# A change to a kernel

A Trainium2 kernel in raw Bass. Each change is traced through the code before it is run; then its result is given, and at the end why.

## The inputs

The reference program's inputs, by name, type and shape:

~~~text
x: float32 [8, 256, 256]
ctx_512: float32 [8, 1601, 64]
L0_xattn_Wq: float32 [2048, 256]
L0_xattn_w_kc_q: float32 [16, 128, 192]
L0_xattn_w_kc_kv: float32 [16, 128, 64]
L0_xattn_W_qr: float32 [16, 192, 64]
L0_xattn_W_kr: float32 [16, 64, 64]
L0_xattn_Wo: float32 [256, 2048]
L0_ffn_W_r: float32 [256, 1]
L0_ffn_b_r: float32 [1]
L0_ffn_W1: float32 [256, 1024]
L0_ffn_b1: float32 [1024]
L0_ffn_W2: float32 [1024, 256]
L0_ffn_b2: float32 [256]
L0_ffn_position_ids: int32 [4, 512]
L0_ffn_cache_position: int32 [512]
L1_xattn_Wq: float32 [256, 256]
L1_xattn_Wkv_expand: float32 [512, 64]
L1_xattn_Wout: float32 [256, 256]
L1_ffn_Wg: float32 [256, 8]
L1_ffn_W1: float32 [8, 256, 352]
L1_ffn_W3: float32 [8, 256, 352]
L1_ffn_W2: float32 [8, 352, 256]
L1_ffn_sw1: float32 [256, 352]
L1_ffn_sw3: float32 [256, 352]
L1_ffn_sw2: float32 [352, 256]
~~~

## The kernel

This version passes the check below. Parts that the changes do not touch are left out, as marked.

~~~python
from contextlib import ExitStack
import numpy as np
import concourse.bass as bass
from concourse import mybir
ALU = mybir.AluOpType
ACT = mybir.ActivationFunctionType
F32 = mybir.dt.float32
F16 = mybir.dt.float16
BF16 = mybir.dt.bfloat16
U32 = mybir.dt.uint32
I32 = mybir.dt.int32
AX = mybir.AxisListType
P = 128
BF_NP = mybir.dt.np(BF16)
B, S, D = 8, 256, 256
L = 1601
ST = S // P
NT = B * ST
DK = D // P
H0, K0, DC, DCQ, R0 = 16, 128, 64, 192, 64
LT = -(-L // P)
# ... lines 22 to 36 left out
def new_semaphore(nc, name):
# ... lines 38 to 57 left out
def phase_prepare(nc, ctx, t, keep):
    def sb(name, shape, dt=F32):
        return ctx.enter_context(nc.sbuf_tensor(name, shape, dt))
    def sem(name):
        return new_semaphore(nc, name)
# ... lines 63 to 104 left out
    in_x = [sem(f"in_x{j}") for j in range(2)]
# ... lines 106 to 130 left out
    with nc.Block() as block:
        @block.sync
        def _(sp):
# ... lines 134 to 150 left out
            for j in range(2):
                tiles = slice(j * NT // 2, (j + 1) * NT // 2)
                sp.dma_start(x[:, tiles], xs[:, tiles]).then_inc(in_x[j], 16)
# ... lines 154 to 176 left out
            sp.dma_start(keep["w2s"][:, 0:4 * P], wqk[:, 0:4 * P]).then_inc(keep["in_wA"], 16)
            sp.dma_start(keep["w2s"][:, 4 * P:6 * P], wqk[:, 4 * P:6 * P]).then_inc(keep["in_wR"], 16)
# ... lines 179 to 182 left out
            sp.wait_ge(keep["in_wA"], 16)
            sp.wait_ge(keep["in_wR"], 16)
# ... lines 185 to 292 left out
        def _(act):
            act.wait_ge(consts, 3)
            for h in range(H0):
# ... lines 296 to 300 left out
                nc.scalar.activation(w2[:, h, :], psA[h % 4][:, 0:DK * DCQ], ACT.Copy).then_inc(a_done, 1)
# ... lines 302 to 310 left out
            def split(h):
                for out, rows in pieces(h, 0):
                    nc.scalar.activation(out, rows, ACT.Copy, scale=w_scale[:, h:h + 1]).then_inc(w_high, 1)
# ... lines 314 to 317 left out
            for g in range(H0 // 2):
                n = A_RT + g
                act.wait_ge(a_full, n + 1)
                nc.scalar.activation(rT[:, 2 * g:2 * g + 2, :].rearrange("r h c -> r (h c)"),
                                     psA[n % 4][0:R0, :], ACT.Copy).then_inc(a_done, 1)
# ... lines 323 to 328 left out
            for g in range(N_M):
# ... lines 330 to 337 left out
                nc.scalar.activation(m[:, 2 * g:2 * g + 2, :, :].rearrange("p h e d -> p (h e d)"),
                                     psD[n % 4][0:HALF, 0:4 * DC], ACT.Copy).then_inc(m_done, 1)
            for g in range(H0 // 2):
                n = A_WOT + g
                act.wait_ge(a_full, n + 1)
                nc.scalar.activation(woT[:, 2 * g:2 * g + 2, :].rearrange("k h e -> k (h e)"),
                                     psA[n % 4][:, :], ACT.Copy).then_inc(a_done, 1)
# ... lines 345 to 352 left out
            for g in range(N_VO):
                n = D_VO + g
                act.wait_ge(d_full, n + 1)
                nc.scalar.activation(wvo[:, 2 * g:2 * g + 2, :].rearrange("p g e -> p (g e)"),
                                     psD[n % 4][:, :], ACT.Copy).then_inc(vo_done, 1)
        @block.vector
        def _(dve):
# ... lines 360 to 390 left out
            for j in range(NT):
                if j % (NT // 2) == 0:
                    dve.wait_ge(in_x[j // (NT // 2)], 16)
# ... lines 394 to 447 left out
def load_heads(queue, t, keep, b):
    for s in range(ST):
        queue.dma_start(keep["acc"][b % 2][:, s],
                        t["acc_scr"][b * H0 + 1:(b + 1) * H0 + 1, :, s, :].rearrange("h p d -> p h d")
                        ).then_inc(keep["in_acc"][b % 2], 16)
def scale_heads(compute, keep, b, s):
    rows = keep["acc"][b % 2][:, s]
    compute.tensor_tensor(rows, rows,
                          keep["rec"][:, b * H0 + 1:(b + 1) * H0 + 1, s:s + 1].broadcast_to([P, H0, DC]),
                          ALU.mult).then_inc(keep["cs_ready"], 1)
def phase_attention0(nc, ctx, t, keep):
    def sb(name, shape, dt=F32):
        return ctx.enter_context(nc.sbuf_tensor(name, shape, dt))
    def sem(name):
        return new_semaphore(nc, name)
    QL = L // 4
    CHUNKS = [(0, QL), (QL, QL), (2 * QL, QL), (3 * QL, L - 3 * QL)]
    PASSES = 2 * len(CHUNKS)
    SPARE = L - 3 * QL
    AHEAD = 4
# ... lines 468 to 475 left out
    in_tab, in_wA, in_wR, in_m, in_xb = (keep[name] for name in ("in_tab", "in_wA", "in_wR", "in_m", "in_xb"))
# ... lines 477 to 493 left out
    W = 2 * DC + 1
    acc = [sb(f"c_acc{i}", [P, ST, W]) for i in range(2)]
# ... lines 496 to 498 left out
    psV = ctx.enter_context(nc.psum_tensor("c_psV", [P, 512], F32))
# ... lines 500 to 510 left out
    mx_full, mx_done, mx_joined, mcol_done = sem("mx_full"), sem("mx_done"), sem("mx_joined"), sem("mcol_done")
    shift_full, shift_done = sem("shift_full"), sem("shift_done")
    s_full, exp_done = sem("s_full"), sem("exp_done")
    rest_done = sem("rest_done")
    pv_done = sem("pv_done")
    pv_drained = sem("pv_drained")
    sent = [sem(f"sent{i}") for i in range(2)]
    zeroed, filled = sem("c_zeroed"), sem("kk2_filled")
    acc_zeroed, summed, inverted = sem("acc_zeroed"), sem("summed"), sem("inverted")
    v_ones, v_high, v_low = sem("v_ones"), sem("v_high"), sem("v_low")
    kt_full, k1_done = sem("kt_full"), sem("k1_done")
    in_kk = [sem(f"in_kk{g}") for g in range(4)]
    in_v = [sem(f"in_v{g}") for g in range(4)]
    in_kkm = [sem(f"in_kkm{c}") for c in range(len(CHUNKS))]
    N = B * H0
# ... lines 526 to 531 left out
    def refill_maxima(queue, b, c):
        c0, w = CHUNKS[c]
        queue.dma_start(kkm[:, c0:c0 + w], KK1[:, bass.ds(b * L + c0, w)]).then_inc(in_kkm[c], 16)
    def refill_scores(queue, b, g):
        c0, c1 = GROUPS[g][0] * P, min(GROUPS[g][1] * P, L)
        for part, rows in ((kk1, slice(0, P)), (kk2, slice(DC, P))):
            queue.dma_start(part[rows, c0:c1], KK1[rows, bass.ds(b * L + c0, c1 - c0)]).then_inc(in_kk[g], 16)
    def refill_values(queue, b, g):
        lo, hi = GROUPS[g]
        queue.dma_start(vb[:, lo:hi, :], V[:, bass.ds(b, 1), lo:hi, :].rearrange("p o t w -> p (o t) w")
                     ).then_inc(in_v[g], 16)
    with nc.Block() as block:
        @block.sync
        def _(sp):
            def load_wA(p):
                sp.dma_start(w2s[:, 0:4 * P], t["w2_scr"][p % NP0, :, 0:4 * P]).then_inc(in_wA, 16)
            def load_wR(p):
                sp.dma_start(w2s[:, 4 * P:6 * P], t["w2_scr"][p % NP0, :, 4 * P:6 * P]).then_inc(in_wR, 16)
            def load_m(p):
                sp.dma_start(ms[:], t["m_scr"][p % NP0].rearrange("p (a b) -> p a b", a=3)).then_inc(in_m, 16)
# ... lines 552 to 565 left out
            for c in range(2, len(CHUNKS)):
# ... lines 567 to 585 left out
            sp.sem_inc(sent[0], 16)
            def step(n, p, u, last=None, x=None):
# ... lines 588 to 602 left out
                if last is not None and u == 1:
                    sp.wait_ge(mx_full, PASSES * (n + 2) + 2)
# ... lines 605 to 608 left out
                if last is not None and u == 3:
                    sp.wait_ge(pv_done, 4 * n + 5)
                    refill_values(sp, last, 0)
                    sp.wait_ge(pv_done, 4 * n + 6)
                    refill_values(sp, last, 1)
                if last is not None and u == 1:
                    sp.wait_ge(mx_full, PASSES * (n + 2) + 4)
                    refill_maxima(sp, last, 1)
                if last is not None and u == 1:
                    sp.wait_ge(mx_full, PASSES * (n + 2) + 6)
# ... lines 619 to 622 left out
                if last is not None and u == 3:
                    sp.wait_ge(pv_done, 4 * n + 7)
                    refill_values(sp, last, 2)
                sp.wait_ge(summed, 2 * n + 2)
                sp.dma_start(t["acc_scr"][n], acc[(u + 1) % 2][:, :, DC:2 * DC]).then_inc(sent[(u + 1) % 2], 16)
                if last is not None and u == 1:
                    sp.wait_ge(mx_full, PASSES * (n + 2) + 8)
                    refill_maxima(sp, last, 3)
# ... lines 631 to 644 stand in the diff
                sp.wait_ge(sent[u], 16 + 16 * H0)
            sp.dma_start(keep["wvo"], keep["wvo_made"][:]).then_inc(keep["in_wvo"], 16)
# ... lines 647 to 666 stand in the diff
                for c in range(DK):
                    for i, (w, x) in enumerate(((0, 0), (0, 1), (1, 0))):
                        if maxima_of is not None and c == DK - 1 and i == 2:
                            pe.wait_ge(mcol_done, 2 * maxima_of + 2)
# ... lines 671 to 673 left out
            def q_first(p, e, out, maxima_of=None):
                if e == 0:
                    pe.wait_ge(in_xb, 32 * (p // NP0) + 32)
                    pe.wait_ge(in_wA, 16 * (p + 1))
# ... lines 678 to 680 left out
            def q_second(p, maxima_of=None):
                pe.wait_ge(in_wR, 16 * (p + 1))
                pe.wait_ge(turnA, 3 * p + 3)
                if not isinstance(p, int) or p > 0:
# ... lines 685 to 687 left out
            def q_lat_high(p):
                pe.wait_ge(rh_done, 2 * p + 2)
                pe.wait_ge(in_m, 16 * (p + 1))
                for e in range(3):
                    for part in range(2):
                        pe.matmul(psQ[:, S:2 * S], msp[:, e, part, :], ropedH[:, e, :],
                                  start=(e == 0 and part == 0), stop=False, skip_group_check=True)
            def q_lat_low(p):
                pe.wait_ge(rl_done, 2 * p + 2)
                for e in range(3):
                    mm = pe.matmul(psQ[:, S:2 * S], msp[:, e, 0, :], ropedL[:, e, :],
                                   start=False, stop=(e == 2), skip_group_check=True)
                mm.then_inc(qk_full, 1)
            def maxima(n, p, k, slot):
                c, st = divmod(k, ST)
                if k == 0:
                    pe.wait_ge(qh_done, 4 * p + 4)
                if k == 1 and not (isinstance(n, int) and n == 0):
                    pe.wait_ge(shift_done, n)
                if not (isinstance(n, int) and n == 0 and k < ST):
                    pe.wait_ge(mx_done, PASSES * n + k - 1)
                c0, w = CHUNKS[c]
                pe.matmul(psM[:, st, 0:w], q1[slot][:, st * P:(st + 1) * P], kkm[:, c0:c0 + w],
                          start=True, stop=True).then_inc(mx_full, 1)
            def shift(n):
                pe.transpose(shiftT, mrow[:], ident16[:]).then_inc(shift_full, 1)
            def scores(n, g, slot, part=None):
                lo, hi = GROUPS[g]
                k0, k1 = part or (0, 2 * (hi - lo))
                if k0 == 0:
                    pe.wait_ge(exp_done, 4 * n + g + 1)
                for k in range(k0, k1):
                    one, i = divmod(k, hi - lo)
                    src, mov = ((kk1, q1), (kk2, q2))[one]
                    r = P if lo + i < LT - 1 else LLAST
                    mm = pe.matmul(psS[g % 2][0:r, i * S:(i + 1) * S],
                                   src[:, (lo + i) * P:(lo + i) * P + r], mov[slot][:, :],
                                   start=(one == 0 and i % 2 == 0), stop=(one == 1), skip_group_check=True)
                if k1 == 2 * (hi - lo):
                    mm.then_inc(s_full, 1)
            def values(n, g, part=None):
                lo, hi = GROUPS[g]
                t0, t1 = part or (0, hi - lo)
                if g == 0:
                    pe.wait_ge(pv_drained, n + 1)
                if t0 == 0:
                    pe.wait_ge(rest_done, 4 * n + g + 1)
                high = prob[g][:].bitcast(BF16).rearrange("p (c t) -> p c t", t=2)[:, :, 1]
                for i in range(lo + t0, lo + t1):
                    r = P if i < LT - 1 else LLAST
                    for st in range(ST):
                        c0 = (i - lo) * S + st * P
                        pe.matmul(psV[:, st * W:(st + 1) * W], high[0:r, c0:c0 + P],
                                  vb[0:r, i, :],
                                  start=(i == 0 and st == 0), stop=False, skip_group_check=True)
                        mm = pe.matmul(psV[:, st * W + DC:(st + 1) * W], rest[g][0:r, c0:c0 + P],
                                       vb[0:r, i, DC:W],
                                       start=False, stop=(i == LT - 1), skip_group_check=True)
                if lo + t1 == hi:
                    mm.then_inc(pv_done, 1)
# ... lines 748 to 757 left out
            pe.sem_inc(pv_done, 4)
# ... lines 759 to 766 left out
            q_lat_high(0)
            q_lat_low(0)
            turn_keys(4)
            turn_keys(5)
            for c in range(len(CHUNKS)):
                pe.wait_ge(in_kkm[c], 16)
            maxima(0, 0, 0, 0)
            maxima(0, 0, 1, 0)
# ... lines 775 to 778 left out
            maxima(0, 0, 2, 0)
            turn_keys(6)
            maxima(0, 0, 3, 0)
            turn_keys(7)
            maxima(0, 0, 4, 0)
            turn_keys(8)
            maxima(0, 0, 5, 0)
            turn_keys(9)
            maxima(0, 0, 6, 0)
            turn_keys(10)
            maxima(0, 0, 7, 0)
# ... lines 790 to 793 left out
            pe.wait_ge(mcol_done, 2)
            shift(0)
            maxima(1, 0, 0, 1)
            turn_keys(14)
            turn_keys(15)
            maxima(1, 0, 1, 1)
            pe.wait_ge(filled, 2)
            for g in range(4):
                pe.wait_ge(in_kk[g], 32)
                pe.wait_ge(in_v[g], 16)
            pe.wait_ge(k1_done, 14)
            scores(0, 0, 0)
            maxima(1, 0, 2, 1)
            maxima(1, 0, 3, 1)
            q_first(2, 0, psV)
            q_first(2, 1, psV)
            q_lat_high(1)
            maxima(1, 0, 4, 1)
            pe.wait_ge(k1_done, 16)
            scores(0, 1, 0)
            q_lat_low(1)
            maxima(1, 0, 5, 1)
            maxima(1, 0, 6, 1)
# ... lines 817 to 823 stand in the diff
                    p2 = (AHEAD // 2) * j + (u + 2) // 2
                    s1, s2 = (u + 1) % AHEAD, (u + 2) % AHEAD
                    scores(n, 2, u, (6, 8))
                    scores(n, 3, u)
# ... lines 828 to 840 stand in the diff
                        q_second(p, maxima_of=n + 1)
                        shift(n + 1)
                    values(n, 0, (2, 4))
                    scores(n + 1, 0, s1, (0, 4))
                    values(n, 1, (0, 2))
                    maxima(n + 2, p2, 1, s2)
                    scores(n + 1, 0, s1, (4, 8))
                    maxima(n + 2, p2, 2, s2)
                    values(n, 1, (2, 4))
                    maxima(n + 2, p2, 3, s2)
                    scores(n + 1, 1, s1, (0, 2))
                    values(n, 2, (0, 1))
                    if u % 2 == 1:
                        pe.wait_ge(turnA, 3 * p + 6)
                    maxima(n + 2, p2, 4, s2)
                    scores(n + 1, 1, s1, (2, 6))
                    maxima(n + 2, p2, 5, s2)
                    scores(n + 1, 1, s1, (6, 8))
                    values(n, 2, (1, 4))
                    maxima(n + 2, p2, 6, s2)
# ... lines 861 to 866 stand in the diff
                act.wait_ge(ready, p + 1)
                if not isinstance(p, int) or p > 0:
                    act.wait_ge(qk_full, p)
                nc.scalar.activation(ropedH[:, blocks, :], roped[:, blocks, :], ACT.Copy).then_inc(rh_done, 1)
            def q_high(p, slot):
                act.wait_ge(qk_full, p + 1)
                for u in range(2):
                    rows = slice(u * DC, (u + 1) * DC)
                    nc.scalar.activation(q1[slot + u][rows, :], psQ[rows, S:2 * S], ACT.Copy,
                                         scale=1.0 / M_UP).then_inc(qh_done, 1)
            def q_other(p, slot):
                act.wait_ge(qh_done, 4 * p + 2)
                for u in range(2):
                    rows, other = slice(u * DC, (u + 1) * DC), slice((1 - u) * DC, (2 - u) * DC)
                    nc.scalar.activation(q1[slot + u][other, :], q1[slot + u][rows, :], ACT.Copy).then_inc(qh_done, 1)
            def shift_copy(n, slot):
                act.wait_ge(shift_full, n + 1)
                for st in range(ST):
                    last = nc.scalar.activation(q2[slot][0:2 * SHIFT_ROWS, st * P:(st + 1) * P],
                                                shiftT[st * 2 * SHIFT_ROWS:(st + 1) * 2 * SHIFT_ROWS, :], ACT.Copy)
                last.then_inc(shift_done, 1)
            def exp(n, g, slot):
                lo, hi = GROUPS[g]
# ... lines 890 to 896 stand in the diff
            def v_top(b):
                nc.scalar.activation(V[:, b, :, DC:2 * DC], kv[:, b], ACT.Copy, scale=kscale[:, 0:1]
                                     ).then_inc(v_high, 1)
            def keys_copy(n):
# ... lines 901 to 903 left out
                nc.scalar.activation(KK1[:, b * L + lo * P:b * L + lo * P + w], psK[n % 4][:, 0:w],
                                     ACT.Copy).then_inc(k1_done, 1)
            act.sem_inc(exp_done, 2)
            act.sem_inc(pv_drained, 1)
# ... lines 908 to 929 left out
            shift_copy(0, 0)
            keys_copy(14)
            keys_copy(15)
            rope_high(1, slice(2, 3), ropedR)
            exp(0, 0, 0)
# ... lines 935 to 949 stand in the diff
                    exp(n + 1, 0, (u + 1) % AHEAD)
                    if u % 2 == 1:
                        q_other(p, u - 1)
                    else:
                        rope_high(p, slice(0, 2), ropedA)
                    exp(n + 1, 1, (u + 1) % AHEAD)
                    act.wait_ge(pv_done, 4 * n + 8)
                    act.wait_ge(sent[u % 2], 16 * (2 * j + u // 2) + 16)
                    nc.scalar.activation(acc[u % 2][:].rearrange("p s w -> p (s w)"), psV[:, 0:ST * W],
# ... lines 959 to 964 stand in the diff
                dve.wait_ge(qA_full, p + 1)
                for e in range(2):
                    nc.vector.tensor_tensor(ropeB[:, 1 - e, :], src[:, e * S:(e + 1) * S],
                                            tabB[:, e * S:(e + 1) * S], ALU.mult).then_inc(turnA, 1)
            def cos_first(src):
                nc.vector.tensor_tensor(ropeA[:], src[:, 0:2 * S], tabA[:, 0:2 * S], ALU.mult).then_inc(turnA, 1)
            def add_first(p):
                dve.wait_ge(turnA, 3 * p + 3)
                if not isinstance(p, int) or p > 0:
# ... lines 974 to 985 left out
            def add_second(p):
                dve.wait_ge(turnR, 3 * p + 3)
                if not isinstance(p, int) or p > 0:
# ... lines 989 to 993 left out
                    rows = slice(u * DC, (u + 1) * DC)
                    nc.vector.scalar_tensor_tensor(out=q2[slot + u][DC:P, :], in0=psQ[rows, S:2 * S],
                                                   scalar=1.0 / M_UP, in1=q1[slot + u][rows, :],
                                                   op0=ALU.mult, op1=ALU.subtract).then_inc(ql_done, 1)
# ... lines 998 to 1004 stand in the diff
                                        ALU.max).then_inc(mx_done, 1)
            def scale_of(n, slot):
                nc.vector.tensor_scalar(exp_scale[slot][:], keep["qk_scale"][:, bass.ds(head(n), 1)], 1.0, None,
                                        ALU.mult).then_inc(mx_joined, 1)
            def join(n):
                dve.wait_ge(mx_done, PASSES * (n + 1))
                nc.vector.tensor_reduce(mx, mxp[:], AX.X, ALU.max).then_inc(mx_joined, 1)
                dve.wait_ge(mx_joined, 2 * n + 2)
                if not isinstance(n, int) or n > 0:
                    dve.wait_ge(shift_full, n)
                m = mx.unsqueeze(2).broadcast_to([P, ST, SHIFT_ROWS])
                nc.vector.tensor_scalar(mcol[:, :, 0:SHIFT_ROWS], m, -SHIFT_MUL, None,
                                        ALU.mult).then_inc(mcol_done, 1)
                dve.wait_ge(mcol_done, 2 * n + 1)
                nc.vector.scalar_tensor_tensor(out=mcol[:, :, SHIFT_ROWS:2 * SHIFT_ROWS], in0=m,
                                               scalar=-SHIFT_MUL, in1=mcol[:, :, 0:SHIFT_ROWS],
                                               op0=ALU.mult, op1=ALU.subtract).then_inc(mcol_done, 1)
# ... lines 1022 to 1026 left out
            for slot in range(AHEAD):
# ... lines 1028 to 1030 left out
            dve.wait_ge(zeroed, AHEAD + 1)
# ... lines 1032 to 1043 left out
            reduce_max(0, 0)
            reduce_max(0, 1)
# ... lines 1046 to 1048 left out
            reduce_max(0, 2)
            reduce_max(0, 3)
            v_rest(5)
            reduce_max(0, 4)
            reduce_max(0, 5)
            v_rest(6)
            reduce_max(0, 6)
            reduce_max(0, 7)
            v_rest(7)
            scale_of(0, 0)
            join(0)
            scale_of(1, 1)
            turn_second(1)
            cos_second(1)
            add_second(1)
            for k in range(PASSES):
                reduce_max(1, k)
                if k == 5:
# ... lines 1067 to 1073 stand in the diff
                    join(n + 1)
                    if u % 2 == 1:
                        turn_first(p + 1, ahead_q)
                        cos_first(ahead_q)
                    reduce_max(n + 2, 0)
# ... lines 1079 to 1083 left out
                    for k in range(1, 4):
                        reduce_max(n + 2, k)
                    if u % 2 == 0:
                        add_first(p)
                    reduce_max(n + 2, 4)
                    if u % 2 == 0:
                        add_second(p)
                    reduce_max(n + 2, 5)
# ... lines 1092 to 1104 stand in the diff
                lo, hi = GROUPS[g]
                r, w = P if hi < LT else LLAST, (hi - lo) * S
                pool.wait_ge(exp_done, 4 * n + g + 3)
                pool.wait_ge(in_v[g], 16 * (n // H0) + 16)
                high = prob[g][:].bitcast(BF16).rearrange("p (c t) -> p c t", t=2)[:, :, 1]
                nc.gpsimd.tensor_tensor(rest[g][0:r, 0:w], prob[g][0:r, 0:w], high[0:r, 0:w],
                                        ALU.subtract).then_inc(rest_done, 1)
            def rope_low(p, blocks, count):
                pool.wait_ge(rh_done, 2 * p + count)
                if not isinstance(p, int) or p > 0:
# ... lines 1115 to 1117 left out
            def total(n, i):
                pool.wait_ge(pv_drained, n + 1)
                nc.gpsimd.tensor_tensor(acc[i][:, :, DC:2 * DC], acc[i][:, :, DC:2 * DC], acc[i][:, :, 0:DC],
                                        ALU.add).then_inc(summed, 1)
                nc.gpsimd.tensor_copy(keep["rec"][:, bass.ds(n, 1), :].rearrange("p o s -> p (o s)"),
                                      acc[i][:, :, 2 * DC]).then_inc(summed, 1)
# ... lines 1124 to 1128 left out
            nc.gpsimd.memset(acc[1][:], 0.0).then_inc(acc_zeroed, 1)
            for p in range(2):
                rope_low(p, slice(0, 2), 1)
                rope_low(p, slice(2, 3), 2)
# ... lines 1133 to 1139 stand in the diff
                    rest_of(n, 2)
                    rest_of(n, 3)
                    total(n, (u + 1) % 2)
                    rest_of(n + 1, 0)
                    if u % 2 == 0:
# ... lines 1145 to 1150 stand in the diff
    def __init__(self, nc, ctx, keep, x, xn, xT, tag, banks):
        def sb(name, shape, dt=F32):
            return ctx.enter_context(nc.sbuf_tensor(tag + name, shape, dt))
        def sem(name):
            return new_semaphore(nc, tag + name)
# ... lines 1156 to 1213 left out
    def scalar_columns(self, act):
        nc = self.nc
        for g in range(NT // 2):
            act.wait_ge(self.full, g + 1)
            nc.scalar.activation(self.xT[:, :, 256 * g:256 * (g + 1)],
                                 self.banks[g % len(self.banks)][:].rearrange("p (c s) -> p c s", c=DK),
                                 ACT.Copy).then_inc(self.done, 1)
CAP = 64
# ... lines 1222 to 1227 left out
def phase_project0_ffn0(nc, ctx, t, keep, ahead, x, xn):
    def sb(name, shape, dt=F32):
        return ctx.enter_context(nc.sbuf_tensor("e_" + name, shape, dt))
    def sem(name):
        return new_semaphore(nc, "e_" + name)
    G = H0 // 2
    acc, wvo, ident = keep["acc"], keep["wvo"], keep["ident"]
# ... lines 1235 to 1266 left out
    in_acc, cs_ready = keep["in_acc"], keep["cs_ready"]
    in_c, in_x, in_w = sem("in_c"), sem("in_x"), sem("in_w")
# ... lines 1269 to 1277 left out
    def scale_batch(engine, compute, b):
        engine.wait_ge(in_acc[b % 2], 32 * (b // 2) + 32)
        for s in range(ST):
            scale_heads(compute, keep, b, s)
    def pair(tile, b):
        return tile[:, ST * b:ST * b + ST]
# ... lines 1284 to 1295 stand in the diff
                if b == 2:
                    sp.dma_start(b1[:], t["L0_ffn_b1"].rearrange("(f p) -> p f", p=P),
                                 allow_slow_non_contiguous=True).then_inc(in_w, 16)
                    sp.dma_start(b2[:], t["L0_ffn_b2"].partition_broadcast(P)).then_inc(in_w, 16)
# ... lines 1300 to 1320 left out
        def _(dve):
# ... lines 1322 to 1328 left out
            def add_rows(b):
                if b == 0:
                    dve.wait_ge(in_x, 16)
# ... lines 1332 to 1392 left out
                                        pair(slot, b).unsqueeze(2).broadcast_to([P, ST, P]),
                                        iota[:].unsqueeze(1).broadcast_to([P, ST, P]),
                                        ALU.is_equal).then_inc(pick_ready, 1)
            nc.vector.memset(eps[:], EPS).then_inc(eps_made, 1)
# ... lines 1397 to 1409 stand in the diff
                    choose(b - 1)
                statistics(b)
                raw_logits(b)
                logits(b)
# ... lines 1414 to 1434 left out
        def _(pe):
            def turn(b):
                for s in range(ST):
                    pe.wait_ge(cs_ready, ST * b + s + 1)
                    for half in range(2):
                        if b > 0:
                            pe.wait_ge(t_done, 4 * (b - 1) + 2 * s + half + 1)
                        for g in range(4):
                            h = 2 * (4 * half + g)
                            mm = pe.transpose(psT[2 * s + half][:, g * P:(g + 1) * P],
                                              acc[b % 2][:, s, h:h + 2, :].rearrange("p h d -> p (h d)"), ident)
# ... lines 1446 to 1538 left out
        def _(act):
# ... lines 1540 to 1559 left out
            for k in range(SEL_T - 1):
                act.wait_ge(g_full, k + 1)
                nc.scalar.activation(xgT[:, :, k * P:(k + 1) * P],
                                     ps[k][:, 0:DK * P].rearrange("p (c s) -> p c s", c=DK),
                                     ACT.Copy).then_inc(g_done, 1)
            for g in range(NT // 4):
                act.wait_ge(pt_full, g + 1)
                nc.scalar.activation(pickT[:, 4 * g:4 * g + 4, :].rearrange("p j c -> p (j c)"), ps[4 + g][:],
                                     ACT.Copy).then_inc(pt_done, 1)
# ... lines 1569 to 1576 left out
NH = P // HD
# ... lines 1578 to 1580 left out
def phase_qkv1(nc, ctx, keep, ahead, x, xn, xT, qT, kT, v):
    def sb(name, shape, dt=F32):
        return ctx.enter_context(nc.sbuf_tensor("f_" + name, shape, dt))
    def sem(name):
        return new_semaphore(nc, "f_" + name)
# ... lines 1586 to 1602 left out
    with nc.Block() as block:
# ... lines 1604 to 1681 left out
        def _(act):
            def keys(n):
# ... lines 1684 to 1687 left out
                nc.scalar.activation(out[:, i], psA[2 * (n // 2 % 2) + i][:].rearrange("p (j s) -> p j s", s=P),
                                     ACT.Copy).then_inc(k_done, 1)
            act.wait_ge(w_full, 1)
            nc.scalar.activation(wkvT[:], psA[0][:], ACT.Copy).then_inc(w_done, 1)
            for g in range(2):
                act.wait_ge(w_full, 2 + g)
                nc.scalar.activation(cT[:, g * 512:(g + 1) * 512], psA[1 + g][:], ACT.Copy).then_inc(w_done, 1)
            act.wait_ge(w_full, 4)
            nc.scalar.activation(wqT[:].rearrange("p c e -> p (c e)"), psA[3][:], ACT.Copy).then_inc(w_done, 1)
# ... lines 1697 to 1700 left out
            for n in range(4):
                act.wait_ge(v_full, 2 * n + 1)
                nc.scalar.activation(v[:, 4 * n:4 * n + 3:2, :], psA[2 * (n % 2)][:].rearrange(
                    "p (u e) -> p u e", u=2), ACT.Copy).then_inc(even_done, 1)
                act.wait_ge(v_full, 2 * n + 2)
                nc.scalar.activation(v[:, 4 * n + 1:4 * n + 4:2, :], psA[2 * (n % 2) + 1][:].rearrange(
                    "p (u e) -> p u e", u=2), ACT.Copy).then_inc(odd_done, 1)
            norm.scalar_columns(act)
            act.wait_ge(wo_full, 1)
            nc.scalar.activation(woT[:].rearrange("p c e -> p (c e)"), psA[0][:], ACT.Copy).then_inc(wo_done, 1)
# ... lines 1711 to 1745 left out
def phase_attention1(nc, ctx, t, keep, ahead, early, last, x, xn, xT, qT, kT, v):
    def sb(name, shape, dt=F32):
        return ctx.enter_context(nc.sbuf_tensor("g_" + name, shape, dt))
    def sem(name):
        return new_semaphore(nc, "g_" + name)
# ... lines 1751 to 1757 left out
    rec = sb("rec", [P, ST * NH])
# ... lines 1759 to 1772 left out
    pv_done = sem("pv_done")
# ... lines 1774 to 1792 left out
    with nc.Block() as block:
# ... lines 1794 to 1821 left out
        def _(pool):
# ... lines 1823 to 1840 left out
            def batch(b, u, first=False):
                if b < B - 1:
                    pool.wait_ge(s_full, UNITS * b + 1)
                    mask_keys(nc, ahead, kT, b + 1, 1 - u)
                    pool.wait_ge(pv_done, UNITS * b + 2)
# ... lines 1846 to 1853 left out
        def _(pe):
            def scores(b, k, u):
                js, w, st = unit(k)
                hh = k // 3
                slot = psS[k % 2]
                if k == 0:
                    pe.wait_ge(in_q[u], 8 * (b - u) + 16)
                    pe.wait_ge(km_ready, b + 1)
                j0, step = js[0], js[1] - js[0]
                for i in range(2):
                    rows = slice(i * 64, (i + 1) * 64)
                    pe.matmul(slot[:, i * 512:(i + 1) * 512], q[u][rows, hh, st * P:(st + 1) * P],
                              km[u][rows, hh, j0:js[-1] + 1:step, 0:w], start=True, stop=True)
                for i in range(2):
                    diag = slot[:, i * 512:(i + 1) * 512].rearrange("p (h k) -> p h k", h=len(js))[:, :, w - P:w]
                    mm = pe.matmul(diag, identb[:], causal[:].unsqueeze(1).broadcast_to([P, len(js), P]),
                                   start=False, stop=True, skip_group_check=True)
                mm.then_inc(s_full, 1)
# ... lines 1872 to 1878 left out
            def values(b, k, u):
                js, w, st = unit(k)
                hs = heads(k)
                hh = k // 3
                n = UNITS * b + k
                pe.wait_ge(pt_done, n + 2)
                if k % 3 == 0:
                    pe.wait_ge(o_done, HH * b + hh + 1)
                    if hh == 0:
                        pe.wait_ge(vm_ready, b + 1)
                order = [(h, kt) for kt in range(w // P) for odd in range(2) for h in hs if h % 2 == odd]
                for m, (h, kt) in enumerate(order):
                    c = 2 * HD * (h // 2)
                    i = hs.index(h) * (w // P) + kt
                    mm = pe.matmul(psO[c:c + 2 * HD, st * P:(st + 1) * P],
                                   vm[u][:, kt * HH + hh, h * P + c:h * P + c + 2 * HD],
                                   pT[k % 2][:, i * P:(i + 1) * P],
                                   start=(k % 3 == 0 and m < 4),
                                   stop=(k % 3 != 1 and m >= 4), skip_group_check=True)
                mm.then_inc(pv_done, 1)
# ... lines 1899 to 1924 left out
            pe.sem_inc(pv_done, 2)
# ... lines 1926 to 1956 left out
        def _(act):
            def exps(b, k):
                w, st = unit(k)[1:]
# ... lines 1960 to 1969 left out
            def copy_r(b, hh):
# ... lines 1971 to 1973 left out
                nc.scalar.activation(rT[:], psX[:, 0:S], ACT.Copy).then_inc(r_copied, 1)
# ... lines 1975 to 2002 left out
        def _(dve):
            def maxima(b, k):
                n = UNITS * b + k
                dve.wait_ge(s_full, n + 1)
                if not isinstance(n, int) or n >= 2:
                    dve.wait_ge(exp_done, n)
                nh = len(heads(k))
                nc.vector.tensor_reduce(bias[k % 2][:, 0:nh], psS[k % 2][:].rearrange("p (h k) -> p h k", h=nh),
                                        AX.X, ALU.max, negate=True).then_inc(bias_ready, 1)
            def drain_t(b, k):
                n = UNITS * b + k
                dve.wait_ge(t_full, n + 2)
                dve.wait_ge(pv_done, n + 1)
                nc.vector.tensor_copy(pT[k % 2][:], psT[:]).then_inc(pt_done, 1)
            def reciprocals(b, hh):
                n = HH * b + hh
                dve.wait_ge(exp_done, UNITS * b + 3 * hh + 4)
                nc.vector.reciprocal(rec[:], sums[:, hh, :]).then_inc(r_chain, 1)
                dve.wait_ge(r_chain, n + 1)
                nc.vector.tensor_copy(recx[:].rearrange("p s h w -> p (s h) w"),
                                      rec[:].unsqueeze(2).broadcast_to([P, ST * NH, HD])).then_inc(r_ready, 1)
            def normalise(b, hh):
                n = HH * b + hh
                dve.wait_ge(r_copied, n + 2)
                dve.wait_ge(pv_done, UNITS * b + 3 * hh + 5)
# ... lines 2028 to 2089 left out
def phase_moe(nc, ctx, t, keep, early, last, x, rows, xT):
    def sb(name, shape, dt=F32):
        return ctx.enter_context(nc.sbuf_tensor("m_" + name, shape, dt))
    def sem(name):
        return new_semaphore(nc, "m_" + name)
# ... lines 2095 to 2107 left out
    scores = sb("scores", [E1, B * S])
# ... lines 2109 to 2142 left out
    sent = [sem(f"m_sent{i}") for i in range(2)]
# ... lines 2144 to 2150 left out
    with nc.Block() as block:
        @block.sync
        def _(sp):
# ... lines 2154 to 2169 left out
            for u in range(2):
                sp.wait_ge(sent[u], 32 * (E1 // 2))
# ... lines 2172 to 2186 left out
        def _(pool):
# ... lines 2188 to 2196 left out
            for e in range(E1):
                for r in range(2):
# ... lines 2199 to 2203 left out
                    ).then_inc(sent[e % 2], 16)
# ... lines 2205 to 2316 left out
        def _(act):
# ... lines 2318 to 2324 left out
            def columns(e):
# ... lines 2326 to 2328 left out
                nc.scalar.activation(xt[e % 2][:].rearrange("p c s -> p (c s)"), psH[3][:],
                                     ACT.Copy).then_inc(xt_done, 1)
            def drain_rows(k):
                act.wait_ge(turned, k + 1 - TURNED)
                nc.scalar.activation(xT[:, :, 256 * k:256 * (k + 1)],
                                     psH[k % len(psH)][:].rearrange("p (c s) -> p c s", c=DK),
                                     ACT.Copy).then_inc(turned_out, 1)
            def drain_scores(q):
                act.wait_ge(scored, q + 1)
                nc.scalar.activation(scores[:, q * 512:(q + 1) * 512], score_slots[q][0:E1, :],
                                     ACT.Copy).then_inc(scored_out, 1)
# ... lines 2340 to 2358 left out
        def _(dve):
# ... lines 2360 to 2380 left out
            def weigh(e):
                for r in range(2):
                    if r == 0 and e >= 2:
                        dve.wait_ge(sent[e % 2], 32 * (e // 2))
# ... lines 2385 to 2388 left out
            ends = slice(NT - ST, NT)
# ... lines 2390 to 2475 left out
def tables():
# ... lines 2477 to 2500 left out
    first = np.repeat(np.arange(B, dtype=np.float32) % 2 * CAP - 1.0, ST)
# ... lines 2502 to 2510 left out
def build(nc, t):
    LIVE.clear()
    with ExitStack() as whole:
        def sb(ctx, name, shape, dt=F32):
            return ctx.enter_context(nc.sbuf_tensor(name, shape, dt))
# ... lines 2516 to 2518 left out
        acc = [kv[:, i * n_acc:(i + 1) * n_acc].rearrange("p (s h d) -> p s h d", s=ST, h=H0) for i in range(2)]
# ... lines 2520 to 2523 left out
        rec = kv[:, B * LT * DC - n_rec:B * LT * DC].rearrange("p (n s) -> p n s", s=ST)
        layer0 = whole.enter_context(ExitStack())
        keep = {
# ... lines 2527 to 2533 left out
            "in_acc": [new_semaphore(nc, f"in_acc{i}") for i in range(2)],
            "in_ident": new_semaphore(nc, "in_ident"),
            "cs_ready": new_semaphore(nc, "cs_ready"),
            "in_wvo": new_semaphore(nc, "in_wvo"),
            **{name: new_semaphore(nc, name) for name in ("in_tab", "in_wA", "in_wR", "in_m", "in_xb",
# ... lines 2539 to 2564 left out
        last = {
            "stats": sb(whole, "l_stats", [P, NT, 6]),
            "agg": sb(whole, "l_agg", [P, NT, 2]),
            "rstd": sb(whole, "l_rstd", [P, NT]),
            "half": sb(whole, "l_half", [P, NT]),
            "tmp": sb(whole, "l_tmp", [P, NT]),
# ... lines 2571 to 2586 left out
        ahead = {
# ... lines 2588 to 2596 left out
            **{name: new_semaphore(nc, "ahead_" + name) for name in (
# ... lines 2598 to 2637 left out
~~~

## The check

Each version is built for the chip and then run in the instruction-level simulator with its race detector on. The run must end, and the outputs must be finite and agree with the reference within bounds. A version can fail by a data race, a semaphore race, a deadlock, NaN or inf, wrong values, a read of memory that it has not written, or a refusal by the build. The simulator fills memory that was never written with NaN and refuses most reads of bytes that still belong to an earlier tile. The race detector takes semaphore waits and drains, with what follows from them, as order. Queue order serves between TensorE's matmuls and transposes, except in the row-tile case below; on another engine it does not order a compute instruction's write after an earlier compute instruction's read, whatever the distance. It also counts as data races, when nothing orders them, two engines on one PSUM bank and 32-partition quadrant, reads included; two matmuls from different row tiles of one tiling mode into one bank and quadrant; and two Pool instructions in which different Q7 cores both read or both write the same 16 partitions, the cores being counted from each operand's start partition. A wait on an engine's compute instruction covers its earlier compute instructions. Most reads of SBUF or PSUM bytes last written under another tensor's name are refused, padding included.

## Change 1, to the kernel above

~~~diff
--- before.py
+++ after.py
@@ -631,14 +631,15 @@
                 if last is not None and u == 3:
                     sp.wait_ge(pv_done, 4 * n + 8)
                     refill_values(sp, last, 3)
-            def batch_steps(b, following):
+            def batch_steps(b, following, ends=False):
                 def four(j, last=None, x=None):
                     for u in range(AHEAD):
                         step(b * H0 + j * AHEAD + u, b * NP0 + j * (AHEAD // 2) + (AHEAD + u) // 2, u, last, x)
                 with sp.Fori(0, H0 // AHEAD - 2) as j:
                     four(j)
                 four(H0 // AHEAD - 2, x=following)
-                four(H0 // AHEAD - 1, last=following)
+                if not ends:
+                    four(H0 // AHEAD - 1, last=following)
             with sp.Fori(0, B - 1) as b:
                 batch_steps(b, b + 1)
             for u in range(2):
@@ -647,20 +648,16 @@
             for i in range(2):
                 load_heads(sp, t, keep, i)
             sp.dma_start(keep["ident"], t["ident"]).then_inc(keep["in_ident"], 16)
-            batch_steps(B - 1, 0)
-            sp.wait_ge(summed, 2 * N + 2)
-            sp.dma_start(t["acc_scr"][N], acc[1][:, :, DC:2 * DC]).then_inc(sent[1], 16)
+            batch_steps(B - 1, 0, ends=True)
+            for n in range(N - AHEAD, N + 1):
+                sp.wait_ge(summed, 2 * n + 2)
+                sp.dma_start(t["acc_scr"][n], acc[(n + 1) % 2][:, :, DC:2 * DC]).then_inc(sent[(n + 1) % 2], 16)
             for u in range(2):
                 sp.wait_ge(sent[u], 16 + 16 * (N // 2))
-            sp.wait_ge(in_wA, 16 * (N // 2 + 4))
-            sp.wait_ge(in_wR, 16 * (N // 2 + 3))
-            for g in range(4):
-                sp.wait_ge(in_kk[g], 32 * (B + 1))
-                sp.wait_ge(in_v[g], 16 * (B + 1))
-            for c in range(len(CHUNKS)):
-                sp.wait_ge(in_kkm[c], 16 * (B + 1))
+            sp.wait_ge(in_wA, 16 * (N // 2 + 2))
+            sp.wait_ge(in_wR, 16 * (N // 2 + 1))
             sp.wait_ge(in_xb, 32 * (B + 1))
-            sp.wait_ge(in_m, 16 * (N // 2 + 3))
+            sp.wait_ge(in_m, 16 * (N // 2 + 1))
         @block.tensor
         def _(pe):
             def q_rows(out, weights, maxima_of=None):
@@ -817,7 +814,7 @@
             maxima(1, 0, 7, 1)
             scores(0, 2, 0, (0, 6))
             pe.wait_ge(turnA, 9)
-            with pe.Fori(0, N // AHEAD) as j:
+            with pe.Fori(0, N // AHEAD - 1) as j:
                 for u in range(AHEAD):
                     n = AHEAD * j + u
                     p = (AHEAD // 2) * j + (AHEAD + u) // 2
@@ -828,13 +825,13 @@
                     if u % 2 == 1:
                         q_first(p + 1, 0, ahead_q)
                         q_first(p + 1, 1, ahead_q)
-                        q_lat_high(p)
-                        q_lat_low(p)
                     values(n, 0, (0, 1))
                     maxima(n + 2, p2, 0, s2)
                     if u % 2 == 1:
                         pe.wait_ge(mcol_done, 2 * n + 4)
                         shift(n + 1)
+                        q_lat_high(p)
+                        q_lat_low(p)
                         values(n, 0, (1, 2))
                     else:
                         values(n, 0, (1, 2))
@@ -861,6 +858,51 @@
                     values(n, 3)
                     scores(n + 1, 2, s1, (0, 6))
                     maxima(n + 2, p2, 7, s2)
+            for u in range(AHEAD):
+                n, s1, s2 = N - AHEAD + u, (u + 1) % AHEAD, (u + 2) % AHEAD
+                scores(n, 2, u, (6, 8))
+                scores(n, 3, u)
+                values(n, 0, (0, 1))
+                if n + 2 < N:
+                    maxima(n + 2, (n + 2) // 2, 0, s2)
+                values(n, 0, (1, 2))
+                if n + 1 < N:
+                    pe.wait_ge(mcol_done, 2 * n + 4)
+                    shift(n + 1)
+                values(n, 0, (2, 4))
+                if n + 1 < N:
+                    scores(n + 1, 0, s1, (0, 4))
+                values(n, 1, (0, 2))
+                if n + 2 < N:
+                    maxima(n + 2, (n + 2) // 2, 1, s2)
+                elif n + 1 < N:
+                    pe.wait_ge(shift_done, n + 2)
+                if n + 1 < N:
+                    scores(n + 1, 0, s1, (4, 8))
+                if n + 2 < N:
+                    maxima(n + 2, (n + 2) // 2, 2, s2)
+                values(n, 1, (2, 4))
+                if n + 2 < N:
+                    maxima(n + 2, (n + 2) // 2, 3, s2)
+                if n + 1 < N:
+                    scores(n + 1, 1, s1, (0, 2))
+                values(n, 2, (0, 1))
+                if n + 2 < N:
+                    maxima(n + 2, (n + 2) // 2, 4, s2)
+                if n + 1 < N:
+                    scores(n + 1, 1, s1, (2, 6))
+                if n + 2 < N:
+                    maxima(n + 2, (n + 2) // 2, 5, s2)
+                if n + 1 < N:
+                    scores(n + 1, 1, s1, (6, 8))
+                values(n, 2, (1, 4))
+                if n + 2 < N:
+                    maxima(n + 2, (n + 2) // 2, 6, s2)
+                values(n, 3)
+                if n + 1 < N:
+                    scores(n + 1, 2, s1, (0, 6))
+                if n + 2 < N:
+                    maxima(n + 2, (n + 2) // 2, 7, s2)
         @block.scalar
         def _(act):
             def rope_high(p, blocks, ready):
@@ -890,7 +932,8 @@
                 r = P if hi < LT else LLAST
                 w = (hi - lo) * S
                 act.wait_ge(s_full, 4 * n + g + 1)
-                act.wait_ge(in_kk[(g + 2) % 4], 32 * ((n + (g + 2) // 4) // H0) + 32)
+                if not (isinstance(n, int) and n + (g + 2) // 4 == N):
+                    act.wait_ge(in_kk[(g + 2) % 4], 32 * ((n + (g + 2) // 4) // H0) + 32)
                 act.wait_ge(pv_done, 4 * n + g + 1)
                 nc.scalar.activation(prob[g][0:r, 0:w], psS[g % 2][0:r, 0:w], ACT.Exp, bias=keep["ln1024"][0:r, :],
                                      scale=exp_scale[slot][0:r, :]).then_inc(exp_done, 1)
@@ -935,15 +978,15 @@
             exp(0, 1, 0)
             q_high(1, 2)
             q_other(1, 2)
-            with act.Fori(0, N // AHEAD) as j:
+            with act.Fori(0, N // AHEAD - 1) as j:
                 for u in range(AHEAD):
                     n = AHEAD * j + u
                     p = (AHEAD // 2) * j + (AHEAD + u) // 2
                     exp(n, 2, u)
                     if u % 2 == 1:
                         exp(n, 3, u)
+                        shift_copy(n + 1, (u + 1) % AHEAD)
                         q_high(p, u - 1)
-                        shift_copy(n + 1, (u + 1) % AHEAD)
                     else:
                         shift_copy(n + 1, (u + 1) % AHEAD)
                         exp(n, 3, u)
@@ -959,6 +1002,21 @@
                                          ACT.Copy).then_inc(pv_drained, 1)
                     if u % 2 == 0:
                         rope_high(p, slice(2, 3), ropedR)
+            for u in range(AHEAD):
+                n = N - AHEAD + u
+                exp(n, 2, u)
+                if n + 1 < N and u % 2 == 0:
+                    shift_copy(n + 1, (u + 1) % AHEAD)
+                exp(n, 3, u)
+                if n + 1 < N and u % 2 == 1:
+                    shift_copy(n + 1, (u + 1) % AHEAD)
+                if n + 1 < N:
+                    exp(n + 1, 0, (u + 1) % AHEAD)
+                    exp(n + 1, 1, (u + 1) % AHEAD)
+                act.wait_ge(pv_done, 4 * n + 8)
+                act.wait_ge(sent[u % 2], 16 * (n // 2) + 16)
+                nc.scalar.activation(acc[u % 2][:].rearrange("p s w -> p (s w)"), psV[:, 0:ST * W],
+                                     ACT.Copy).then_inc(pv_drained, 1)
         @block.vector
         def _(dve):
             def turn_first(p, src):
@@ -998,7 +1056,7 @@
             def reduce_max(n, k):
                 c, st = divmod(k, ST)
                 dve.wait_ge(mx_full, PASSES * n + k + 1)
-                if st == 0:
+                if st == 0 and not (isinstance(n, int) and n + (c + 1) // len(CHUNKS) == N):
                     dve.wait_ge(in_kkm[(c + 1) % len(CHUNKS)],
                                 16 * ((n + (c + 1) // len(CHUNKS)) // H0) + 16)
                 nc.vector.tensor_reduce(mxp[:, st, c:c + 1], psM[:, st, 0:CHUNKS[c][1]], AX.X,
@@ -1067,7 +1125,7 @@
                     turn_first(2, psV)
                     cos_first(psV)
             q_low(1, 2)
-            with dve.Fori(0, N // AHEAD) as j:
+            with dve.Fori(0, N // AHEAD - 1) as j:
                 for u in range(AHEAD):
                     n = AHEAD * j + u
                     p = (AHEAD // 2) * j + (AHEAD + u) // 2
@@ -1092,13 +1150,22 @@
                     reduce_max(n + 2, 6)
                     scale_of(n + 2, (u + 2) % AHEAD)
                     reduce_max(n + 2, 7)
-            dve.wait_ge(summed, 2 * H0 + 2)
-            first = keep["rec"][:, 1:H0 + 1, :]
+            for u in range(AHEAD - 1):
+                n = N - AHEAD + u
+                join(n + 1)
+                if n + 2 < N:
+                    for k in range(PASSES):
+                        if k == PASSES - 1:
+                            scale_of(n + 2, (u + 2) % AHEAD)
+                        reduce_max(n + 2, k)
+            dve.wait_ge(summed, 2 * (B - 1) * H0 + 2)
+            first = keep["rec"][:, 1:(B - 1) * H0 + 1, :]
             nc.vector.reciprocal(first, first).then_inc(inverted, 1)
             dve.wait_ge(inverted, 1)
-            dve.wait_ge(keep["in_acc"][0], 32)
-            for s in range(ST):
-                scale_heads(nc.vector, keep, 0, s)
+            for b in range(2):
+                dve.wait_ge(keep["in_acc"][b], 32)
+                for s in range(ST):
+                    scale_heads(nc.vector, keep, b, s)
         @block.gpsimd
         def _(pool):
             def rest_of(n, g):
@@ -1133,7 +1200,7 @@
             rest_of(0, 0)
             pool.wait_ge(acc_zeroed, 1)
             pool.wait_ge(v_low, B)
-            with pool.Fori(0, N // AHEAD) as j:
+            with pool.Fori(0, N // AHEAD - 1) as j:
                 for u in range(AHEAD):
                     n = AHEAD * j + u
                     rest_of(n, 1)
@@ -1145,6 +1212,13 @@
                         p = (AHEAD // 2) * j + (AHEAD + u) // 2
                         rope_low(p, slice(0, 2), 1)
                         rope_low(p, slice(2, 3), 2)
+            for n in range(N - AHEAD, N):
+                rest_of(n, 1)
+                rest_of(n, 2)
+                rest_of(n, 3)
+                total(n, (n + 1) % 2)
+                if n + 1 < N:
+                    rest_of(n + 1, 0)
             total(N, 1)
 class Norm:
     POOL_TILES = 3
@@ -1284,12 +1358,12 @@
     with nc.Block() as block:
         @block.sync
         def _(sp):
-            sp.dma_start(x[:], t["x"].rearrange("b (s p) d -> p (b s) d", p=P)).then_inc(in_x, 16)
             sp.dma_start(br[:], t["L0_ffn_b_r"].partition_broadcast(P)).then_inc(in_c, 16)
             sp.dma_start(wr[:], t["L0_ffn_W_r"].rearrange("d o -> (d o)").partition_broadcast(P)).then_inc(in_c, 16)
             sp.dma_start(upper[:], t["upper"]).then_inc(in_c, 16)
             sp.dma_start(iota[:], t["iota"]).then_inc(in_c, 16)
             sp.dma_start(base[:], t["cap_base"]).then_inc(in_c, 16)
+            sp.dma_start(x[:], t["x"].rearrange("b (s p) d -> p (b s) d", p=P)).then_inc(in_x, 16)
             for b in range(2, B):
                 sp.wait_ge(t_full, 4 * (b - 2) + 4)
                 load_heads(sp, t, keep, b)
@@ -1397,13 +1471,13 @@
             nc.vector.memset(onesb[:], 1.0).then_inc(ones_made, 1)
             nc.vector.memset(onesf[:], 1.0).then_inc(ones_made, 1)
             nc.vector.memset(spare[:], 0.0).then_inc(eps_made, 1)
-            later = keep["rec"][:, H0 + 1:B * H0 + 1, :]
+            later = keep["rec"][:, (B - 1) * H0 + 1:B * H0 + 1, :]
             nc.vector.reciprocal(later, later).then_inc(inverted, 1)
             dve.wait_ge(ones_made, 2)
             dve.wait_ge(inverted, 1)
             dve.wait_ge(in_c, 80)
             for b in range(B):
-                if b + 1 < B:
+                if 0 < b < B - 1:
                     scale_batch(dve, nc.vector, b + 1)
                 add_rows(b)
                 if b > 0:
~~~

### Trace

1. The hunks, in order.
- sync: `batch_steps(..., ends=True)` drops the last four steps of the last batch, their weight loads and their refills. A plain loop sends heads to `acc_scr`. Final waits shrink on `in_wA`, `in_wR`, `in_m`, and those on `in_kk`, `in_v`, `in_kkm` go.
- tensor: loop of N//AHEAD - 1 = 31 trips. In odd steps `q_lat_high/low(p)` move behind `shift(n + 1)`. An unrolled tail covers n = 124..127.
- scalar: `exp` skips an `in_kk` wait for n = 127, `shift_copy` goes before `q_high`, and there is a tail.
- vector: guard on `in_kkm`, 31 trips, tail. The reciprocal covers `rec` 1..112, and batches 0 and 1 are scaled here.
- gpsimd: 31 trips, tail.
- next phase: `x` load placed after the constants, `later` = 113..128, `scale_batch` for 0 < b < 7.

2. Weight counts. N = 128, so sync now runs 124 steps, 62 pairs. The old totals, 68 for wA, 67 for wR and m, came from 64 pairs plus 4 and 3 initial loads. Now 62+4 = 66 and 62+3 = 65, matching `N // 2 + 2` and `N // 2 + 1`. The last loop trip, j=30, u=3, has p=63 and still calls `q_first(64)`. It waits `in_wA` 16*65 (66 loads exist) and `in_xb` 32*(64//8)+32 = 288. Is that xb load gone? No, `four(H0 // AHEAD - 2, x=following)` is kept.

3. Refills. `in_kk[g]` ends at 32*8, `in_v` and `in_kkm` at 16*8. Exp of n=127, g=2,3 would ask 32*9. The guard `n + (g + 2) // 4 == N` skips exactly these. For g=0,1 the wait is 32*(127//16)+32 = 256, met. `reduce_max(127, 6)` has c=3, 127+1 = 128, skipped; c=0..2 ask 128, met. `rest_of` asks at most 128. The last refills are still awaited by scalar, vector and Pool, so removing the sync waits leaves no unawaited load.

4. Output sends. Steps 0..123 give `sent[0]` 16+62*16 = 1008 and `sent[1]` 992. Tail n=124 sends acc[1], making `sent[1]` 1008. Scalar at n=124 asks `sent[0]` 16*62+16 = 1008, met. At n=125 it asks `sent[1]` 1008, met by that send. n=126 asks `sent[0]` 1024, from the send at n=125. n=128 sends acc[1] after `total(N, 1)`. Both end at 1040 = 16+16*64. `summed` 2n+2 matches two increments per total.

5. Moved `q_lat`. Could PE and ACT wait on each other? PE: `maxima(n+2, p2, 0, s2)` needs `qh_done` 4*p2+4. At u=1, p2 = 2j+1 while p = 2j+2; at u=3, 2j+2 against 2j+3. The needed pair is older. Then `mcol_done` 2n+4 comes from `join(n + 1)`, first in the vector step and needing only `maxima(n+1)`. `shift` then `q_lat` follow; ACT does `shift_copy`, then `q_high` on `qk_full`. The orders agree. In vector, `turn_first(p + 1, ahead_q)` needs `q_first`, issued earlier, and `reduce_max(n+2,0)` needs a maxima issued before the `mcol_done` wait. No cycle.

6. Does `q_high(p, u - 1)` overwrite q1 in use? At n=4j+1 it writes slots 0 and 1, and slot 1 is head n. The last reader, `scores(n, 3, u)`, is issued before `q_lat_low`, whose `qk_full` ACT awaits. The Trainium skill's TensorE page says MATMULs complete in program order, so the wait covers it.

7. Banks. The definition of `shiftT` is left out. `maxima` at k=1 waits `shift_done` n and k=0 does not, consistent with `shiftT` beside psM's st=1 columns. In the tail `maxima(n+2, .., 1)` keeps that wait. `shift(n+1)` follows `mcol_done` 2n+4, which covers every reduction of head n+1. If `shiftT` were in psQ, the old order would already have set `shift` beside `q_high` reading psQ with no wait. The PSUM page's bank rule is thus kept by these waits.

8. `ahead_q`, also left out, is released by `turnA` 3p+6 before `scores(n+1,1,(2,6))`. For p=63 that is 195, from `turn_first(64)` and `cos_first(64)`, both in trip 30. The tail has no `q_first`, so it needs none of this.

9. The tail drops `q_second`, which carried waits. Is q2's high half for heads 126 and 127 ordered? `q_low(63)`'s call site is in left-out lines of the vector loop, where its place fits the last trip. `scores(126, 0, .., (4, 8))` comes after `maxima(127, .., 1)` waiting `shift_done` 127. That needs `shift(126)`, then `mcol_done` from `join(126)`, a later vector instruction than the whole loop. A wait covers earlier ones, so it closes.
For head 127, at n=126, there is no maxima; `elif n + 1 < N: pe.wait_ge(shift_done, n + 2)` waits 128 before part (4,8). Part (0,4) uses only one=0, that is kk1 and q1, ordered by `qh_done` 256.

10. Vector tail. n=124: join(125), reduces 126; n=125: join(126), reduces 127; n=126: join(127). The loop ended with join(124) and reduces of 125. `mx_joined` at join(127): 128 scales plus 128 joins = 256 = 2*127+2. Rewriting mxp follows the `mx_joined` wait, so write after read is ordered. `scale_of(127)` precedes join(127), hence `exp(127, 0)` through shift and `s_full`.

11. Scalar and Pool tails. `exp(n+1, 0)` waits `pv_done` 4n+5, initial 4 plus four groups each for heads before n and g=0 of n; PE issues `values(n,0,(2,4))` before the scores of n+1 that need a further exp. `scores(n+1,1)` waits `exp_done` 4n+6, which is exp(n,3), already issued. `rest_of(n, g)` waits 4n+g+3, just exp(n,g). `values(n+1,0)` waits `pv_drained` n+2, incremented by ACT after `pv_done` 4n+8, and all groups of n precede it. The tail runs out cleanly.

12. Reciprocals. total(n) writes rec[n]; `summed` 226 means totals 0..112 finished, and the slice is 1..112. Pool writes 113..128 meanwhile, which is disjoint. `later` takes 113..128, 16 rows, each inverted once. Scaling of batches 0 and 1 uses rows 1..32 and waits `in_acc[b]` 32; both `load_heads` are issued before the final batch. `cs_ready` gets 4 here, then batches 2..7 at b=1..6, all 16 in order. `turn(b)` asks at most 2b+2. At b=1 `scale_batch(2)` waits `in_acc[0]` 64, whose load needs `t_full` 4 from turn(0), already enabled. No circle.

13. The `x` load: `add_rows(0)` waits `in_x` 16 and the constants `in_c` 80. Issue order does not matter to either.

14. No fault found. The riskiest access is the tail's read of q2 for heads 126 and 127 without `q_second`'s waits; it closes with `shift_done` through `mcol_done`, and for 127 by the `elif` wait. What remains open is left-out code: `shiftT`, `ahead_q`, the place of `q_low`. The forecast is a pass.

Verdict before the run: it passes the check (chance of passing: 88 in 100).

### Result

The version passed the check. It also gave the right result on a Trainium2 chip.

## Why change 1 passed

A near version failed with a data race:

~~~text
RaceCondition: Single-core race (core 0)
READ(c_q2_3) without proper synchronization with prior op WRITE(c_q2_3) which is Activation instruction #1424, but this READ is only synchronized with Activation instructions through #1423.
Prior Instruction I-3253 : ACT Activation wait:S[shift_full]>=128 out=[dt.float16@c_q2_3_set:[[256, 32], [1, 128]]] in=[dt.float16@c_psM_set+1826:[[2048, 32], [1, 128]], 0, 1, 0] func=ActivationFunctionType.Copy 
[cut]
~~~

From that version to this one:

~~~diff
--- before.py
+++ after.py
@@ -876,4 +876,6 @@
                 if n + 2 < N:
                     maxima(n + 2, (n + 2) // 2, 1, s2)
+                elif n + 1 < N:
+                    pe.wait_ge(shift_done, n + 2)
                 if n + 1 < N:
                     scores(n + 1, 0, s1, (4, 8))
~~~

The weakest place is the drained tail at n = 126. Elsewhere, PE reads `q2` for head n+1 only after `maxima(n + 2, ..., 1, s2)`. That call carries `pe.wait_ge(shift_done, n)` for its own head, so head n+1's `shift_copy` has finished. At n = 126 there is no head 128, and that maxima, with its wait, is gone.

The replacement is `elif n + 1 < N: pe.wait_ge(shift_done, n + 2)`, here 128. `shift_done` gains one per head, so 128 includes `shift_copy(127, 3)`. It stands before `scores(n + 1, 0, s1, (4, 8))`, the first part with `one == 1`, which reads `q2`. Part (0, 4) reads only `kk1` and `q1`.

The near version lacks these two lines. Its message names ACT's write of `c_q2_3` with `S[shift_full]>=128`, which is `shift_copy` for head 127 (127 % 4 = 3), and a read synchronized only through #1423, short of #1424. The reader is not named; likely it is the first `q2` matmul of that (4, 8) part. No wait that PE makes before that part covers the copy: `scores(127, 0)` waits `exp_done` 509, which is `exp(126, 2)`, issued just before `shift_copy(127, 3)`, and the `mcol_done` wait of 256 stands before `shift(127)`, for which the copy itself waits. The wait of 510, on `exp(126, 3)`, would cover it, but stands only before `scores(127, 1)`. The rule comes from the check and the message: a cross-engine read needs a wait covering the write.

The trace in hindsight. The forecast was right. Step 9 decided it: it found that head 127 has no following maxima and closed the gap with the `elif` wait of 128, the very line whose absence fails in the near version. One clause is too strong: step 5 says that `join(n + 1)` needs only `maxima(n+1)`, but it also waits `shift_full` n+1, from `shift(n)`; PE issues that one step earlier, so the finding of no cycle stands. Step 2 inferred the initial load counts, and steps 7, 8 and 9 leaned on left-out lines for `shiftT`, `ahead_q` and the call of `q_low(63)`. The message settles one: the copy reads `c_psM_set+1826` with a row of 2048 float16 elements, so `shiftT` lies in the second of psM's two banks, the st = 1 side, as step 7 supposed; its psQ case is moot. The pass shows no race in the other two.

To carry over. When a software-pipelined loop is peeled so that its tail omits work for heads that do not exist, list the semaphore waits inside each omitted call and check whether a later read of another buffer relied on them; restate such a wait in the last steps before that read.
